# A change to a kernel

A Trainium2 kernel in raw Bass. Each change is traced through the code before it is run; then its result is given, and at the end why.

## The kernel

This version passes the check below. Parts that the changes do not touch are left out, as marked.

~~~python
from contextlib import ExitStack
import concourse.bass as bass
from concourse import mybir
F32 = mybir.dt.float32
F32R = mybir.dt.float32r
BF16 = mybir.dt.bfloat16
I32 = mybir.dt.int32
ALU = mybir.AluOpType
ACT = mybir.ActivationFunctionType
AX = mybir.AxisListType
P = 128
B, T, D = 8, 512, 128
TT = T // P
HEADS, DH = 16, 64
INNER = HEADS * DH
PAIRS = HEADS // 2
NF = 32
E, NSH, TOPK = 8, 2, 2
GROUPS = NSH + E
CAPACITY = -(-5 * B * T * TOPK // (4 * E))
# ... lines 21 to 23 left out
PARTS = 4
# ... lines 25 to 33 left out
class Steps:
    def __init__(self, eng, sem, base=0):
        self.eng, self.sem, self.base, self.n = eng, sem, base, 0
    def mark(self, ins):
        ins.then_inc(self.sem, 1)
        self.n += 1
    def wait(self):
        self.eng.wait_ge(self.sem, self.base + self.n)
    def link(self, ins):
        self.mark(ins)
        self.wait()
def macaron(nc, x, w_gate_up, w_down, gate_t, w_qk, w_v, w_out, b_out, fproj, bproj,
            rope, fourier, consts, consts_b, sel, out):
    with ExitStack() as ctx:
# ... lines 48 to 51 left out
        x_tok = sb("x_tok", [P, B, TT, D])
# ... lines 53 to 56 left out
        gate_w = sb("gate_w", [P, E])
        gate_hi = sb("gate_hi", [P, E], F32R)
        gate_lo = sb("gate_lo", [P, E], F32R)
        qk_hi = sb("qk_hi", [P, PAIRS, PARTS, P], F32R)
        qk_lo = sb("qk_lo", [P, PAIRS, PARTS, P], F32R)
# ... lines 62 to 64 left out
        bo = sb("bo", [P, 1])
        rope_t = sb("rope_t", [P, 2, T])
        fenc = sb("fenc", [P, 2, T])
        ident = sb("ident", [P, P])
        ident_b = sb("ident_b", [P, P], BF16)
        before_b = sb("before_b", [P, P], BF16)
        ones_b = sb("ones_b", [P, P], BF16)
        lower = sb("lower", [P, E, E])
        sel_b = sb("sel_b", [P, E, P], BF16)
        x_hi = sb("x_hi", [P, T], F32R)
        x_lo = sb("x_lo", [P, T], F32R)
# ... lines 76 to 87 left out
        st_qk = work[:, 0:PAIRS * PARTS * P].rearrange("p (a b n) -> p a b n", a=PAIRS, b=PARTS)
# ... lines 89 to 107 left out
        rope_tmp = sb("rope_tmp", [P, PARTS, T])
# ... lines 109 to 115 left out
        fourier_s, fproj_s = work[0:NF, free:free + T], work[0:NF, free + T:free + T + P]
        bproj_s = sb("bproj_s", [P, 1])
        bank = [ctx.enter_context(nc.psum_tensor(f"bank{i}", [P, T], F32)) for i in range(8)]
        in_x, in_ffn, in_att, in_small = sem("in_x"), sem("in_ffn"), sem("in_att"), sem("in_small")
        in_first, in_fourier, in_x0 = sem("in_first"), sem("in_fourier"), sem("in_x0")
        consts_ready = sem("consts_ready")
        w_hi_ready, w_lo_ready = sem("w_hi_ready"), sem("w_lo_ready")
        fenc_ps, fenc_ready = sem("fenc_ps"), sem("fenc_ready")
        dve_step = {ph: sem(f"dve_step_{ph}") for ph in ("setup", "f1", "att", "f2")}
        stored = sem("stored")
        q_split = sem("q_split")
        k_own_low = sem("k_own_low")
        k_far_high = sem("k_far_high")
        block = ctx.enter_context(nc.Block())
# ... lines 130 to 154 stand in the diff
            act.wait_ge(fenc_ps, 1)
            nc.scalar.activation(fenc[:, 1, :], bank[6][:], ACT.Identity, bias=bproj_s[:, 0:1]).then_inc(fenc_ready, 1)
            act.wait_ge(fenc_ready, 1)
            nc.scalar.activation(fenc[:, 0, :], fenc[:, 1, :], ACT.Copy, scale=QSCALE).then_inc(fenc_ready, 1)
        def ffn_weights_high(act):
            act.wait_ge(in_ffn, 32)
            nc.scalar.activation(gu_hi[:].rearrange("p g n -> p (g n)"), st_gu, ACT.Copy).then_inc(w_hi_ready, 1)
            nc.scalar.activation(down_hi[:].rearrange("p g n -> p (g n)"), st_down, ACT.Copy).then_inc(w_hi_ready, 1)
        def setup_dve(dve):
            nc.vector.memset(ones_b[:], 1.0).then_inc(consts_ready, 1)
            nc.vector.memset(comb_t[:], 0.0).then_inc(consts_ready, 1)
        def gate_low(dve):
            dve.wait_ge(w_hi_ready, 1)
            nc.vector.tensor_tensor(gate_lo[:], gate_w[:], gate_hi[:], ALU.subtract).then_inc(w_lo_ready, 1)
        def gate_up_low(dve):
            dve.wait_ge(w_hi_ready, 2)
            nc.vector.tensor_tensor(gu_lo[:].rearrange("p g n -> p (g n)"), st_gu,
                                    gu_hi[:].rearrange("p g n -> p (g n)"), ALU.subtract).then_inc(w_lo_ready, 1)
        def down_low(dve):
            dve.wait_ge(w_hi_ready, 3)
            nc.vector.tensor_tensor(down_lo[:].rearrange("p g n -> p (g n)"), st_down,
                                    down_hi[:].rearrange("p g n -> p (g n)"), ALU.subtract).then_inc(w_lo_ready, 1)
        def setup_pe(pe):
            pe.wait_ge(in_fourier, 48)
            nc.tensor.matmul(bank[6][:], fproj_s, fourier_s, start=True, stop=True).then_inc(fenc_ps, 1)
        def norm_stage(steps, n, xb):
            even, odd = stats[:, :, 0:3], stats[:, :, 3:6]
            steps.wait()
            if n == 0:
                for t in range(TT):
                    steps.mark(nc.vector.bn_stats(stats[:, t, :], xb(t)))
            elif n == 1:
                steps.mark(nc.vector.tensor_tensor(mv[:, :, 0], even[:, :, 1], odd[:, :, 1], ALU.add))
                steps.mark(nc.vector.tensor_tensor(mv[:, :, 1], even[:, :, 1], odd[:, :, 1], ALU.subtract))
                steps.mark(nc.vector.tensor_tensor(ve[:], even[:, :, 2], odd[:, :, 2], ALU.add))
            elif n == 2:
                steps.mark(nc.vector.tensor_scalar(mean[:], mv[:, :, 0], 0.5, None, ALU.mult))
                steps.mark(nc.vector.tensor_scalar(rs[:], ve[:], 1.0 / D, EPS, ALU.mult, ALU.add))
                steps.mark(nc.vector.tensor_tensor(nt[:, 0, :], mv[:, :, 1], mv[:, :, 1], ALU.mult))
            elif n == 3:
                steps.mark(nc.vector.scalar_tensor_tensor(ve[:], nt[:, 0, :], 0.25, rs[:], ALU.mult, ALU.add))
            elif n == 4:
                steps.mark(nc.vector.tensor_scalar(rsi[:], ve[:].bitcast(I32), 1, None, ALU.logical_shift_right))
            elif n == 5:
                steps.mark(nc.vector.tensor_scalar(rs[:].bitcast(I32), rsi[:], -1, RSQRT_MAGIC, ALU.mult, ALU.add))
            elif n < LN_STAGES - 1:
                if n % 3 == 0:
                    steps.mark(nc.vector.tensor_tensor(nt[:, 0, :], ve[:], rs[:], ALU.mult))
                    steps.mark(nc.vector.tensor_scalar(nt[:, 2, :], rs[:], -0.5, None, ALU.mult))
                elif n % 3 == 1:
                    steps.mark(nc.vector.tensor_tensor(nt[:, 1, :], nt[:, 0, :], rs[:], ALU.mult))
                else:
                    steps.mark(nc.vector.scalar_tensor_tensor(rs[:], nt[:, 1, :], -3.0, nt[:, 2, :],
                                                              ALU.add, ALU.mult))
            else:
                for t in range(TT):
                    last = nc.vector.tensor_scalar(xn[:, t, :], xb(t), mean[:, t:t + 1], rs[:, t:t + 1],
                                                   ALU.subtract, ALU.mult)
                    if t < TT - 1:
                        steps.mark(last)
                return last
        def layer_norm(steps, xb):
            for n in range(LN_STAGES):
                last = norm_stage(steps, n, xb)
            return last
        def ffn(tag, last, follow=None):
            s = {n: sem(f"{tag}_{n}") for n in (
                "xn_ready", "xt_ps", "x_hi_ready", "x_lo_ready", "logits_t", "logits_copied", "logits",
                "shifted", "exps", "masks", "pos", "comb_parts", "comb_ps", "comb_ready", "gu_ps", "silu",
                "gated", "weight_ps", "hidden", "hid_hi_ready", "hid_lo_ready", "y_ps", "y_copied",
                "yt_ps", "x_done")}
            G, U, C = (bank[0], bank[1]), (bank[2], bank[3]), (bank[4], bank[5])
            Y, M = bank[6], bank[7]
            YT = C[1]
            M_log = M[:, 0:TT * E]
            M_comb = M[0:SPLIT3 * E, 0:T // 2].bitcast(BF16)
            step_sem, route_sem = dve_step[tag], sem(f"{tag}_route_step")
            x2_hi, x2_lo = q_st[:, 0], q_st[:, 1]
            hid = work[:, 4096 + INNER:4096 + INNER + NH * T].rearrange("p (n t) -> p n t", n=NH)
            y_f, log_t = rope_tmp[:, 0, :], rope_tmp[:, 1, :]
            LAG_Y = 4
# ... lines 236 to 241 stand in the diff
            def groups(eng, step, end):
                for k in range(OPEN):
                    step(0, k, False, True)
                with eng.Fori(0, B - 1) as b:
                    for k in range(OPEN, GROUPS):
                        step(b, k, True, True)
                    for k in range(OPEN):
                        step(b + 1, k, True, True)
                for k in range(OPEN, GROUPS):
                    step(B - 1, k, True, False)
                end(B)
            def group(b, k):
# ... lines 254 to 258 left out
            def pe(pe):
                def front(b):
                    pe.wait_ge(s["xn_ready"], b + 1)
                    for t in range(TT):
                        ins = nc.tensor.transpose(M[:, t * P:(t + 1) * P], xn[:, t, :], ident[:])
                    ins.then_inc(s["xt_ps"], 1)
                def gate(b):
                    pe.wait_ge(s["x_hi_ready"], b + 1)
                    pe.wait_ge(s["x_lo_ready"], b + 1)
                    for n, (w, a) in enumerate(((gate_hi, x2_hi), (gate_hi, x2_lo), (gate_lo, x2_hi))):
                        ins = nc.tensor.matmul(M[0:E, :], w[:], of_batch(a, b), start=(n == 0), stop=(n == 2))
                    ins.then_inc(s["logits_t"], 1)
                def turn_logits(b):
                    pe.wait_ge(s["logits_copied"], b + 1)
                    for t in range(TT):
                        ins = nc.tensor.transpose(M[:, t * P:(t + 1) * P], log_t[:, t * P:(t + 1) * P], ident[:])
                    ins.then_inc(s["logits"], 1)
                def gate_up(b, k, before, more):
                    if k == 0:
                        pe.wait_ge(s["x_lo_ready"], b + 1)
                    for dst, j, read in ((G[k % 2], 0, "silu"), (U[k % 2], GROUPS, "gated")):
# ... lines 280 to 283 left out
                        for n, (w, a) in enumerate(((gu_hi, x2_hi), (gu_lo, x2_hi), (gu_hi, x2_lo))):
# ... lines 285 to 287 left out
                def positions(b):
                    pe.wait_ge(s["masks"], b + 1)
                    nc.tensor.matmul(M_log, before_b[:], mask_b[:].rearrange("p t e -> p (t e)"),
# ... lines 291 to 298 left out
                def combine_t(b):
                    pe.wait_ge(s["comb_parts"], b + 1)
                    for t in range(TT):
                        ins = nc.tensor.transpose(M_comb[:, t * P:(t + 1) * P],
                                                  comb3[:, t, :, :].rearrange("p a e -> p (a e)"), ident_b[:])
                    ins.then_inc(s["comb_ps"], 1)
                def weights(b, k):
# ... lines 306 to 312 left out
                    nc.tensor.matmul(C[k % 2][:], sel_b[:, e, :], comb_t[:],
                                     start=True, stop=True).then_inc(s["weight_ps"], 1)
                def project(b, k, before):
# ... lines 316 to 318 left out
                    for n, (w, a) in enumerate(((down_hi, hid_hi), (down_lo, hid_hi), (down_hi, hid_lo))):
                        ins = nc.tensor.matmul(Y[:], w[:, k, :], a[:, k % 2, :], start=(k == 0 and n == 0),
                                               stop=(k == GROUPS - 1 and n == 2))
                    ins.then_inc(s["y_ps"], 1)
                def transpose_y(b):
                    pe.wait_ge(s["y_copied"], b)
                    pe.wait_ge(s["hidden"], b * E)
                    for t in range(TT):
                        ins = nc.tensor.transpose(YT[:, t * P:(t + 1) * P], y_f[:, t * P:(t + 1) * P], ident[:])
                    ins.then_inc(s["yt_ps"], 1)
                def between(b, k, before, more):
                    if k == GATE_AT and more:
                        gate(b + 1)
                    if k < 2 and before:
                        weights(b - 1, GROUPS + k - 2)
                    if k - 2 >= NSH:
                        weights(b, k - 2)
                    if k == POSITIONS_AT:
                        positions(b)
                    if before or k >= LAG_Y:
# ... lines 339 to 344 stand in the diff
                        transpose_y(b)
                    if follow and not more:
                        follow["tensor"](pe, k)
                    if more:
                        if k == FRONT_AT:
                            front(b + 1)
                        if k == LOGITS_AT:
                            turn_logits(b + 1)
                def end(b):
                    weights(b - 1, GROUPS - 2)
                    weights(b - 1, GROUPS - 1)
                    for k in range(LAG_Y):
                        project(*behind(b, k, LAG_Y), True)
                    transpose_y(b)
                if tag == "f1":
                    pe.wait_ge(in_first, 32)
                    front(0)
# ... lines 362 to 370 stand in the diff
                    front(0)
                    gate(0)
                    turn_logits(0)
                groups(pe, step, end)
            def act(act):
                def x_high(b):
                    act.wait_ge(s["xt_ps"], b + 1)
                    nc.scalar.activation(of_batch(x2_hi, b), M[:], ACT.Copy).then_inc(s["x_hi_ready"], 1)
                def copy_logits(b):
                    act.wait_ge(s["logits_t"], b + 1)
                    nc.scalar.activation(log_t, M[:], ACT.Copy).then_inc(s["logits_copied"], 1)
# ... lines 382 to 398 left out
                def copy_y(b):
                    act.wait_ge(s["y_ps"], b * GROUPS)
                    nc.scalar.activation(y_f, Y[:], ACT.Copy, scale=0.5).then_inc(s["y_copied"], 1)
# ... lines 402 to 423 left out
                if tag == "f1":
# ... lines 425 to 427 left out
                if tag == "f2":
                    act.wait_ge(q_split, B * PAIRS)
                    act.wait_ge(k_own_low, B * PAIRS)
                    act.wait_ge(k_far_high, B * PAIRS)
                groups(act, step, end)
            def dve(dve):
# ... lines 434 to 437 left out
                def x_low(b):
                    dve.wait_ge(s["x_hi_ready"], b + 1)
                    nc.vector.tensor_tensor(of_batch(x2_lo, b), M[:], of_batch(x2_hi, b),
                                            ALU.subtract).then_inc(s["x_lo_ready"], 1)
                def route_stage(n, b):
# ... lines 443 to 454 left out
                    elif n == 4:
                        routed.mark(tt(big(2), big(1), per_e(small_t(2)), ALU.mult))
# ... lines 457 to 461 left out
                    elif n == 6:
                        routed.mark(tt(pair_ge[:], pair_ge[:], lower[:].unsqueeze(1).broadcast_to([P, TT, E, E]),
                                      ALU.mult))
# ... lines 465 to 470 left out
                    elif n == 10:
                        dve.wait_ge(s["masks"], b + 1)
                        routed.mark(tt(big(4), big(2), mask_b[:], ALU.mult))
# ... lines 474 to 481 left out
                    elif n == 14:
                        routed.mark(tt(big(5), big(4), per_e(small_t(5)), ALU.mult))
                    elif n == 15:
                        dve.wait_ge(s["pos"], b + 1)
                        routed.mark(nc.vector.scalar_tensor_tensor(big(6), before_it, float(CAPACITY), big(5),
                                                                  ALU.is_lt, ALU.mult))
# ... lines 488 to 502 left out
                def gated(b, k, before):
# ... lines 504 to 512 left out
                    nc.vector.tensor_tensor(dst, act_g[:, k % 2, :], U[k % 2][:],
                                            ALU.mult).then_inc(s["gated"], 1)
                def weighted(b, k):
# ... lines 516 to 519 left out
                    nc.vector.tensor_tensor(hid[:, k % NH, :], prod[:, k % 2, :], C[k % 2][:],
                                            ALU.mult).then_inc(s["hidden"], 1)
                def residual(b):
                    dve.wait_ge(s["yt_ps"], b)
                    xb = x_tok[:, bass.ds(b - 1, 1), :, :].rearrange("p a t d -> p (a t d)")
                    nc.vector.tensor_tensor(xb, YT[:], xb, ALU.add).then_inc(s["x_done"], 1)
                    dve.wait_ge(s["x_done"], b)
                def norm_and_route(norms, b_norm, routes, b_route):
                    for n in range(max(len(norms), len(routes))):
                        if n < len(routes):
                            route_stage(routes[n], b_route)
                        if n < len(norms):
                            ins = norm_stage(steps, norms[n], x_tile(b_norm & (B - 1)))
                            if ins is not None:
                                ins.then_inc(s["xn_ready"], 1)
                def step(b, k, before, more):
                    if k == 3 and before:
                        residual(b)
                    gated(b, k, before)
                    if k == 0 and before:
# ... lines 540 to 555 stand in the diff
                        follow["low"](dve, b)
                    if follow and not more:
                        follow["vector"](dve, k)
                def end(b):
                    weighted(b - 1, GROUPS - 1)
                    residual(b)
                steps, routed = Steps(dve, step_sem), Steps(dve, route_sem)
                routed.mark(nc.vector.memset(count[:], 0.0))
                routed.mark(nc.vector.memset(count_b[:], 0.0))
                if tag == "f1":
                    dve.wait_ge(in_x0, 16)
                    layer_norm(steps, lambda t: x_tok[:, 0, t, :]).then_inc(s["xn_ready"], 1)
                    gate_low(dve)
                    x_low(0)
# ... lines 570 to 578 stand in the diff
                    route_stage(0, 0)
                    route_stage(1, 0)
                for k in (7, 8, 9):
                    norm_and_route((), 1, ROUTE_EARLY_AT[k], 0)
                for k in range(OPEN):
                    step(0, k, False, True)
                first, first_routed = steps.n, routed.n
                with dve.Fori(0, B - 1) as b:
                    steps = Steps(dve, step_sem, b * LN_STEPS + first)
                    routed = Steps(dve, route_sem, b * ROUTE_STEPS + first_routed)
                    for k in range(OPEN, GROUPS):
                        step(b, k, True, True)
# ... lines 591 to 593 left out
                for k in range(OPEN, GROUPS):
                    step(B - 1, k, True, False)
                end(B)
            def pool(pool):
# ... lines 598 to 605 left out
                with pool.Fori(0, B - 1) as b:
# ... lines 607 to 610 left out
                for k in range(2, GROUPS):
                    hidden_low(B - 1, k, True)
            def sync(sp):
                if last:
                    with sp.Fori(0, B) as b:
                        sp.wait_ge(s["x_done"], b + 1)
                        sp.dma_start(out[bass.ds(b, 1)].rearrange("a (t p) d -> p (a t) d", p=P),
                                     x_tok[:, bass.ds(b, 1)].rearrange("p a t d -> p (a t) d")).then_inc(stored, 16)
                    sp.wait_ge(stored, 16 * B)
            early_steps = []
            def early_norm(dve, n):
                if n == 0:
                    early_steps.append(Steps(dve, step_sem))
# ... lines 624 to 630 stand in the diff
                "v_ps", "v_ready", "scores", "maxes", "probs", "pt_ps", "pt_ready", "o_ps",
                "rec_ready", "rec_t_ps", "rec_t_ready", "rec_ps", "rec_copied", "o_ready",
                "y_ps", "y_copied", "yt_ps", "x_done")}
            S, PT = (bank[0], bank[1]), (bank[2], bank[3])
            O, R, J, Y = bank[4], bank[5], bank[6], bank[7]
            R_t = R[0:SPLIT3 * UNITS, 0:P // 2].bitcast(BF16)
            y_end = prob[:, 0, :]
            rec_t = comb_t[:, 0:P]
            step_sem, pool_step = dve_step["att"], sem("pool_step")
            ORDER = (2, 3, 0, 1)
            OWN = (slice(0, DH), slice(DH, P))
            FAR = (slice(DH, P), slice(0, DH))
            PARTS_AT = {0: (0,), 1: (1,), 2: (2, 3)}
            PART_BANK = (J, R, J, R)
            V_BANK = (Y, O, PT[0], PT[1])
# ... lines 646 to 652 stand in the diff
            REC_STEPS = 5
# ... lines 654 to 670 stand in the diff
                                     scale=QSCALE).then_inc(w_hi_ready, 1)
            def qk_low(dve, b):
                dve.wait_ge(w_hi_ready, b + 4)
                pair = bass.ds(b, 1)
                nc.vector.tensor_tensor(qk_lo[:, pair, 2:4], st_qk[:, pair, 2:4], qk_hi[:, pair, 2:4], ALU.subtract)
                nc.vector.scalar_tensor_tensor(qk_lo[:, pair, 0:2], st_qk[:, pair, 0:2], QSCALE,
                                               qk_hi[:, pair, 0:2], ALU.mult, ALU.subtract).then_inc(w_lo_ready, 1)
            def early_act(act, k):
                if k in (FILL_AT + 1, FILL_AT + 2):
                    cols = slice((k - FILL_AT - 1) * T, (k - FILL_AT) * T)
                    nc.scalar.activation(v_hi[:, cols], st_v[:, cols], ACT.Copy).then_inc(w_hi_ready, 1)
                if k == EARLY_FRONT:
# ... lines 683 to 694 stand in the diff
                    nc.vector.tensor_tensor(v_lo[:, cols], st_v[:, cols], v_hi[:, cols],
                                            ALU.subtract).then_inc(w_lo_ready, 1)
# ... lines 697 to 702 stand in the diff
                with eng.Fori(0, B - 1) as b:
                    for j in range(OPEN, PAIRS):
                        pair(b, j, 2, True)
                    for j in range(OPEN):
                        pair(b + 1, j, 2, True)
                for j in range(OPEN, PAIRS):
                    pair(B - 1, j, 2, False)
                end(B - 1)
            def unit_of(b, j, u):
# ... lines 712 to 718 stand in the diff
                def roped(b, j, i):
                    pe.wait_ge(s["roped"], b * (PAIRS * PARTS) + (j * PARTS + i + 1))
                def project(b, j, i):
                    if i >= 2:
                        roped(b, j, i - 2)
                    for n, (w, a) in enumerate(((qk_hi, x_hi), (qk_lo, x_hi), (qk_hi, x_lo))):
                        ins = nc.tensor.matmul(PART_BANK[i][:], w[:, j % PAIRS, ORDER[i], :], a[:],
                                               start=(n == 0), stop=(n == 2))
                    ins.then_inc(s["qk_ps"], 1)
                def values(b, half, t, to=J):
                    if t and to is J:
                        pe.wait_ge(s["v_ready"], b * (2 * TT) + (half * TT + t))
                    cols = slice(half * T, (half + 1) * T)
                    tok = slice(t * P, (t + 1) * P)
                    for n, (a, w) in enumerate(((x_hi, v_hi), (x_lo, v_hi), (x_hi, v_lo))):
                        ins = nc.tensor.matmul(to[:], a[:, tok], w[:, cols], start=(n == 0), stop=(n == 2))
                    ins.then_inc(s["v_ps"], 1)
                def scores(b, j, u, first):
# ... lines 737 to 743 left out
                    for i, k in enumerate((k_hh, k_ll)):
# ... lines 745 to 747 left out
                def transposes(b, j, u, first=False):
# ... lines 749 to 751 left out
                    for k in range(TT):
                        ins = nc.tensor.transpose(PT[u % 2][:, k * P:(k + 1) * P],
                                                  prob[:, u % NP, k * P:(k + 1) * P], ident[:])
# ... lines 755 to 766 left out
                def transpose_reciprocals(b, j):
                    pe.wait_ge(s["rec_ready"], b * PAIRS + (j + 1))
                    nc.tensor.transpose(R_t, rec3[:, j % 2].rearrange("p a h t -> p (a h t)"), ident_b[:])\
                      .then_inc(s["rec_t_ps"], 1)
                def reciprocals(b, j):
                    pe.wait_ge(s["rec_t_ready"], b * PAIRS + (j + 1))
                    for qt in range(TT):
                        for h in range(2):
                            ins = nc.tensor.matmul(R[h * DH:(h + 1) * DH, qt * P:(qt + 1) * P],
                                                   sel_b[:, h * TT + qt, 0:DH], rec_t, start=True, stop=True)
                    ins.then_inc(s["rec_ps"], 1)
                def project_out(b, j):
                    pe.wait_ge(s["o_ready"], b * PAIRS + (j + 1))
                    j = j % PAIRS
                    nc.tensor.matmul(Y[:], wo[:, j, :], o_t[:, j % 2, :], start=(j == 0),
                                     stop=(j == PAIRS - 1)).then_inc(s["y_ps"], 1)
                def transpose_y(b, y):
                    pe.wait_ge(s["y_copied"], b)
                    for t in range(TT):
                        ins = nc.tensor.transpose(Y[:, t * P:(t + 1) * P], y[:, t * P:(t + 1) * P], ident[:])
                    ins.then_inc(s["yt_ps"], 1)
                def pair(b, j, before, more):
                    nxt = more or j < PAIRS - 1
                    batch_before = not (isinstance(b, int) and b == 0)
                    for u in range(UNITS):
                        scores(b, j, u, before == 0)
                        if nxt:
                            if u == 0 and j == PAIRS - 1:
                                pe.wait_ge(s["x_lo_ready"], b + 2)
# ... lines 796 to 799 left out
                            for i in PARTS_AT.get(u, ()):
                                project(b, j + 1, i)
                        if (j, u) == (FRONT_PAIR, FRONT_UNIT) and more:
                            roped(b, j + 1, 2)
                            front(b + 1)
                        if j in V_PAIR and u in V_AT and (more or j != PAIRS - 1):
                            if u == V_AT[0]:
                                roped(b, j + 1, 2)
# ... lines 808 to 814 left out
                        if before and u == 5:
                            if nxt:
                                roped(b, j + 1, 3)
                            transpose_reciprocals(b, j - 1)
                        if before == 2 and u == 6:
                            if j == 2 and batch_before:
                                pe.wait_ge(s["x_done"], b)
# ... lines 822 to 825 left out
                            transpose_y(b, y_t)
                def end(b):
                    j = PAIRS - 1
                    for u in range(UNITS - LAG, UNITS):
                        transposes(b, j, u)
                    pe.wait_ge(s["rec_copied"], b * PAIRS + j)
                    transpose_reciprocals(b, j)
                    project_out(b, j - 1)
                    for k in range(TT):
                        apply_v(b, j, k)
                    reciprocals(b, j)
                    project_out(b, j)
# ... lines 838 to 848 stand in the diff
            def act(act):
                def x_high(b):
                    act.wait_ge(s["xt_ps"], b + 1)
                    nc.scalar.activation(x_hi[:], J[:], ACT.Copy).then_inc(s["x_hi_ready"], 1)
                def values(b, half, t, of=J):
                    act.wait_ge(s["v_ps"], b * (2 * TT) + (half * TT + t + 1))
                    nc.scalar.activation(v_all[:, t, half * T:(half + 1) * T], of[:], ACT.Copy)\
                      .then_inc(s["v_ready"], 1)
                def exponentials(b, j, u, first):
                    act.wait_ge(s["maxes"], unit_of(b, j, u + 1))
                    if not first or u >= NP:
                        act.wait_ge(s["pt_ps"], unit_of(b, j, u + 1 - NP))
# ... lines 861 to 869 left out
                def far_high(b, j):
                    act.wait_ge(s["added"], b * (2 * PAIRS) + (2 * j + 1))
                    for h in range(2):
                        ins = nc.scalar.activation(k_hh[FAR[h], j % 2, h, :], rope_tmp[OWN[h], 2, :], ACT.Copy)
# ... lines 874 to 877 left out
                def spread_reciprocals(b, j, before):
# ... lines 879 to 881 left out
                    nc.scalar.activation(rec_all[:], R[:], ACT.Copy).then_inc(s["rec_copied"], 1)
                def copy_y(b, to):
                    act.wait_ge(s["y_ps"], b * PAIRS)
                    nc.scalar.activation(to, Y[:], ACT.Identity, bias=bo[:, 0:1]).then_inc(s["y_copied"], 1)
# ... lines 886 to 913 left out
                act.wait_ge(w_lo_ready, W_ALL)
# ... lines 915 to 918 left out
            def dve(dve):
                def x_low(b):
                    dve.wait_ge(s["x_hi_ready"], b + 1)
                    nc.vector.tensor_tensor(x_lo[:], J[:], x_hi[:], ALU.subtract).then_inc(s["x_lo_ready"], 1)
                def rope_part(b, j, i):
                    dve.wait_ge(s["qk_ps"], b * (PAIRS * PARTS) + (j * PARTS + i + 1))
                    nc.vector.tensor_tensor(rope_tmp[:, ORDER[i], :], PART_BANK[i][:], rope_t[:, ORDER[i] % 2, :],
                                            ALU.mult).then_inc(s["roped"], 1)
                def k_own_high(b, j):
                    dve.wait_ge(s["added"], b * (2 * PAIRS) + (2 * j + 1))
                    for h in range(2):
                        ins = nc.vector.tensor_copy(k_hh[OWN[h], j % 2, h, :], rope_tmp[OWN[h], 2, :])
                    ins.then_inc(s["own_high"], 1)
                def k_far_low(b, j):
                    dve.wait_ge(s["own_high"], b * PAIRS + (j + 1))
                    for h in range(2):
                        steps.mark(nc.vector.tensor_tensor(k_ll[FAR[h], j % 2, h, :], rope_tmp[OWN[h], 2, :],
                                                           k_hh[OWN[h], j % 2, h, :], ALU.subtract))
                def q_high(b, j):
                    dve.wait_ge(s["added"], b * (2 * PAIRS) + (2 * j + 2))
                    for h in range(2):
                        steps.mark(nc.vector.tensor_copy(q_st[OWN[h], j % 2, h, :], rope_tmp[OWN[h], 0, :]))
                def q_low(b, j):
                    steps.wait()
                    for h in range(2):
                        ins = nc.vector.tensor_tensor(q_st[FAR[h], j % 2, h, :], rope_tmp[OWN[h], 0, :],
# ... lines 945 to 965 left out
                def normalise(b, j):
                    dve.wait_ge(s["o_ps"], b * PAIRS + (j + 1))
                    dve.wait_ge(s["rec_copied"], b * PAIRS + (j + 1))
                    nc.vector.tensor_tensor(o_t[:, j % 2, :], O[:], rec_all[:], ALU.mult).then_inc(s["o_ready"], 1)
                def residual(b):
                    dve.wait_ge(s["yt_ps"], b)
                    which = slice(b - 1, b) if isinstance(b, int) else bass.ds(b - 1, 1)
                    xb = x_tok[:, which, :, :].rearrange("p a t d -> p (a t d)")
                    nc.vector.tensor_tensor(xb, Y[:], xb, ALU.add).then_inc(s["x_done"], 1)
                    dve.wait_ge(s["x_done"], b)
                def pair(b, j, before, more):
                    nxt = more or j < PAIRS - 1
                    batch_before = not (isinstance(b, int) and b == 0)
                    for u in range(UNITS):
# ... lines 980 to 982 left out
                        if nxt:
                            for i in PARTS_AT.get(u, ()):
                                rope_part(b, j + 1, i)
                            {3: k_own_high, 4: k_far_low, 5: q_high, 6: q_low}.get(u, nothing)(b, j + 1)
# ... lines 987 to 994 left out
                        if more and (j, u) in NORM_AT:
                            ins = norm_stage(steps, NORM_AT.index((j, u)), x_tile(b + 1))
                            if ins is not None:
                                ins.then_inc(s["xn_ready"], 1)
                        if not more and (j, u) in NORM_AT:
                            ffn2["early_norm"](dve, NORM_AT.index((j, u)))
                def end(b):
                    j = PAIRS - 1
                    normalise(b, j - 1)
                    for n in range(REC_STEPS):
                        reciprocals(b, j, n)
# ... lines 1006 to 1014 stand in the diff
                q_high(0, 0)
                q_low(0, 0)
                for j in range(OPEN):
                    pair(0, j, min(j, 2), True)
                first = steps.n
                per = LN_STEPS + (REC_STEPS - 1 + 4) * PAIRS
                with dve.Fori(0, B - 1) as b:
                    steps = Steps(dve, step_sem, b * per + first)
                    for j in range(OPEN, PAIRS):
                        pair(b, j, 2, True)
                    for j in range(OPEN):
                        pair(b + 1, j, 2, True)
                    assert steps.n == per, (steps.n, per)
                steps = Steps(dve, step_sem, (B - 1) * per + first)
                for j in range(OPEN, PAIRS):
                    pair(B - 1, j, 2, False)
                end(B - 1)
            def pool(pool):
                def rotate(g, parity):
                    tmp = lambda part: rope_tmp[:, part, :]
                    steps = Steps(pool, pool_step, g * 3)
                    pool.wait_ge(s["roped"], g * PARTS + 2)
                    steps.link(nc.gpsimd.tensor_tensor(tmp(3), tmp(3), fenc[:, 1, :], ALU.add))
                    nc.gpsimd.tensor_tensor(tmp(2), tmp(2), tmp(3), ALU.add).then_inc(s["added"], 1)
                    pool.wait_ge(s["roped"], g * PARTS + PARTS)
# ... lines 1040 to 1049 left out
                with pool.Fori(0, B * PAIRS // 2) as two:
                    rotate(two * 2, 0)
                    rotate(two * 2 + 1, 1)
            return dict(tensor=pe, scalar=act, vector=dve, gpsimd=pool, x_done=s["x_done"],
                        early=dict(tensor=early_pe, scalar=early_act, vector=early_dve, fill_at=FILL_AT,
                                   high=qk_high, low=qk_low))
        def x_tile(b):
            return lambda t: x_tok[:, bass.ds(b, 1), t, :].rearrange("p a d -> p (a d)")
        att = attention()
        ffn1, ffn2 = ffn("f1", False, follow=att["early"]), ffn("f2", True)
        @block.sync
        def _(sp):
            setup_sync(sp)
            ffn2["sync"](sp)
        @block.scalar
        def _(act):
            setup_act(act)
            ffn1["scalar"](act)
# ... lines 1068 to 1070 left out
        def _(dve):
            setup_dve(dve)
            ffn1["vector"](dve)
# ... lines 1074 to 1076 left out
        def _(pe):
            setup_pe(pe)
            ffn1["tensor"](pe)
# ... lines 1080 to 1082 left out
        def _(pool):
            ffn1["gpsimd"](pool)
            att["gpsimd"](pool)
            ffn2["gpsimd"](pool)
def kernel(L0_attn_x, L0_attn_w_qkv, L0_attn_w_fproj, L0_attn_b_fproj, L0_attn_w_out, L0_attn_b_out,
# ... lines 1088 to 1098 left out
    qk = qk.reshape(PARTS, PAIRS, P, D).transpose(3, 1, 0, 2)
# ... lines 1100 to 1103 left out
    fproj = a(L0_attn_w_fproj).T
# ... lines 1105 to 1109 left out
    rope = np.stack([cos, sin]).astype(np.float32)
    rope = np.concatenate([rope, rope], axis=1).transpose(1, 0, 2)
    nf = np.arange(1, NF // 2 + 1, dtype=np.float32)
    fa = (nf[:, None] * pos[None, :]).astype(np.float64)
    fourier = np.concatenate([np.sin(fa), np.cos(fa)]).astype(np.float32)
    ident = np.eye(P, dtype=np.float32)
    lower = np.zeros((P, P), np.float32)
    lower[:, :E * E] = (np.arange(E)[None, :] < np.arange(E)[:, None]).reshape(-1)
    before = np.triu(np.ones((P, P), np.float32), 1)
    sel = np.zeros((P, E, P), np.float32)
    for r in range(SPLIT3 * E):
        sel[r, r % E] = 1.0
    bf = ml_dtypes.bfloat16
    arrays = {
# ... lines 1124 to 1126 left out
        "gate_t": a(L0_ffn_gate_w).T,
# ... lines 1128 to 1130 left out
        "b_out": a(L0_attn_b_out)[:, None],
        "fproj": np.concatenate([fproj, fproj], axis=1),
        "bproj": np.concatenate([a(L0_attn_b_fproj)] * 2)[:, None],
        "rope": rope.reshape(P, -1),
        "fourier": fourier,
        "consts": np.stack([ident, lower]),
        "consts_b": np.stack([before, ident]).astype(bf),
        "sel": sel.reshape(P, -1).astype(bf),
# ... lines 1139 to 1141 left out
    for name, v in arrays.items():
        v = np.ascontiguousarray(v)
        inputs[f"in_{name}"] = v
        args.append(nc.dram_tensor(f"in_{name}", v.shape, mybir.dt.from_np(v.dtype), kind="ExternalInput").ap())
    out = nc.dram_tensor("out", (B, T, D), F32, kind="ExternalOutput").ap()
# ... lines 1147 to 1149 left out
~~~

## The check

Each version is built for the chip and then run in the instruction-level simulator with its race detector on. The run must end, and the outputs must be finite and agree with the reference within bounds. A version can fail by a data race, a semaphore race, a deadlock, NaN or inf, wrong values, a read of memory that it has not written, or a refusal by the build. The simulator fills memory that was never written with NaN and refuses most reads of bytes that still belong to an earlier tile.

## Change 1, to the kernel above

~~~diff
--- before.py
+++ after.py
@@ -130,25 +130,25 @@
         progs = {e: [] for e in ("sync", "scalar", "vector", "tensor", "gpsimd")}
         def setup_sync(sp):
             sp.dma_start(x_tok[:, 0], x[0].rearrange("(t p) d -> p t d", p=P)).then_inc(in_x0, 16)
+            sp.dma_start(ident[:], consts[0]).then_inc(in_first, 16)
+            sp.dma_start(gate_w[:], gate_t).then_inc(in_first, 16)
             sp.dma_start(st_gu, w_gate_up).then_inc(in_ffn, 16)
+            sp.dma_start(fourier_s, fourier).then_inc(in_fourier, 16)
+            sp.dma_start(fproj_s, fproj).then_inc(in_fourier, 16)
+            sp.dma_start(bproj_s[:], bproj).then_inc(in_fourier, 16)
+            sp.dma_start(lower[:].rearrange("p a b -> p (a b)"), consts[1][:, 0:E * E]).then_inc(in_small, 16)
             sp.dma_start(st_down, w_down).then_inc(in_ffn, 16)
+            sp.dma_start(before_b[:], consts_b[0]).then_inc(in_small, 16)
+            sp.dma_start(ident_b[:], consts_b[1]).then_inc(in_small, 16)
+            sp.dma_start(sel_b[:].rearrange("p e m -> p (e m)"), sel).then_inc(in_small, 16)
             for b in range(1, B):
                 sp.dma_start(x_tok[:, b], x[b].rearrange("(t p) d -> p t d", p=P)).then_inc(in_x, 16)
             sp.dma_start(work[:, 0:PAIRS * PARTS * P], w_qk).then_inc(in_att, 16)
             sp.dma_start(st_v, w_v).then_inc(in_att, 16)
             sp.dma_start(wo[:].rearrange("p g d -> p (g d)"), w_out).then_inc(in_att, 16)
+            sp.dma_start(rope_t[:].rearrange("p a t -> p (a t)"), rope).then_inc(in_att, 16)
+            sp.dma_start(bo[:], b_out).then_inc(in_att, 16)
         def setup_act(act):
-            act.dma_start(ident[:], consts[0]).then_inc(in_first, 16)
-            act.dma_start(gate_w[:], gate_t).then_inc(in_first, 16)
-            act.dma_start(fourier_s, fourier).then_inc(in_fourier, 16)
-            act.dma_start(fproj_s, fproj).then_inc(in_fourier, 16)
-            act.dma_start(bproj_s[:], bproj).then_inc(in_fourier, 16)
-            act.dma_start(before_b[:], consts_b[0]).then_inc(in_small, 16)
-            act.dma_start(ident_b[:], consts_b[1]).then_inc(in_small, 16)
-            act.dma_start(lower[:].rearrange("p a b -> p (a b)"), consts[1][:, 0:E * E]).then_inc(in_small, 16)
-            act.dma_start(sel_b[:].rearrange("p e m -> p (e m)"), sel).then_inc(in_small, 16)
-            act.dma_start(rope_t[:].rearrange("p a t -> p (a t)"), rope).then_inc(in_small, 16)
-            act.dma_start(bo[:], b_out).then_inc(in_small, 16)
             act.wait_ge(in_first, 32)
             nc.scalar.activation(gate_hi[:], gate_w[:], ACT.Copy).then_inc(w_hi_ready, 1)
             act.wait_ge(in_fourier, 48)
@@ -236,6 +236,7 @@
             OPEN = 4
             NORM_EARLY_AT = {5: range(0, 1), 6: range(1, 4), 7: range(4, 7), 8: range(7, 9), 9: range(9, 11)}
             NORM_AT = {0: range(11, 13), 1: range(13, 15), 2: range(15, 16)}
+            NORM_FIRST_AT = {0: range(0, 4), 1: range(4, 10), 2: range(10, 16)}
             ROUTE_EARLY_AT = {6: range(0, 2), 7: range(2, 5), 8: range(5, 6), 9: range(6, 8)}
             ROUTE_AT = {0: range(8, 14), 1: range(14, 20)}
             FRONT_AT, GATE_AT, LOGITS_AT, EXP_AT, POSITIONS_AT, COMBINE_AT = 4, 6, 6, 7, 2, 3
@@ -339,6 +340,8 @@
                         project(*behind(b, k, LAG_Y), before)
                 def step(b, k, before, more):
                     gate_up(b, k, before, more)
+                    if k == LAG_Y - 1 and not before:
+                        pe.wait_ge(w_lo_ready, 3)
                     if k == COMBINE_AT:
                         combine_t(b)
                     if k == 3 and before:
@@ -362,9 +365,9 @@
                     pe.wait_ge(w_lo_ready, 1)
                     gate(0)
                     turn_logits(0)
-                    pe.wait_ge(in_small, 16 * 6)
+                    pe.wait_ge(in_small, 16 * 4)
                     pe.wait_ge(consts_ready, 2)
-                    pe.wait_ge(w_lo_ready, 3)
+                    pe.wait_ge(w_lo_ready, 2)
                     pe.wait_ge(fenc_ready, 1)
                 else:
                     pe.wait_ge(att["x_done"], B)
@@ -540,16 +543,15 @@
                         weighted(b - 1, GROUPS - 1)
                     if k - 1 >= NSH:
                         weighted(b, k - 1)
-                    if k == 0 and not before:
-                        if tag == "f1":
-                            dve.wait_ge(in_x, 16 * (B - 1))
-                        for early in NORM_EARLY_AT:
-                            norm_and_route(NORM_EARLY_AT[early], 1, (), 0)
+                    if k == 0 and not before and tag == "f1":
+                        down_low(dve)
+                        dve.wait_ge(in_x, 16 * (B - 1))
                     if more:
                         if k == FRONT_AT:
                             x_low(b + 1)
                         norm_and_route(NORM_EARLY_AT.get(k, ()), b + 2, ROUTE_EARLY_AT.get(k, ()), b + 1)
-                        norm_and_route(NORM_AT.get(k, ()), b + 1, ROUTE_AT.get(k, ()), b)
+                        norm_and_route((NORM_AT if before else NORM_FIRST_AT).get(k, ()), b + 1,
+                                       ROUTE_AT.get(k, ()), b)
                     if k == COMBINE_AT - 1:
                         combine_ready(b, before)
                     if follow and k == follow["fill_at"]:
@@ -570,9 +572,8 @@
                     gate_up_low(dve)
                     route_stage(0, 0)
                     route_stage(1, 0)
-                    down_low(dve)
-                    dve.wait_ge(in_small, 16 * 6)
-                    dve.wait_ge(w_lo_ready, 3)
+                    dve.wait_ge(in_small, 16 * 4)
+                    dve.wait_ge(w_lo_ready, 2)
                 else:
                     steps.n = LN_STEPS
                     x_low(0)
@@ -624,7 +625,8 @@
                 ins = norm_stage(early_steps[0], n, lambda t: x_tok[:, 0, t, :])
                 if ins is not None:
                     ins.then_inc(s["xn_ready"], 1)
-            return dict(tensor=pe, scalar=act, vector=dve, gpsimd=pool, sync=sync, early_norm=early_norm, x_done=s["x_done"])
+            return dict(tensor=pe, scalar=act, vector=dve, gpsimd=pool, sync=sync, early_norm=early_norm, x_done=s["x_done"],
+                        xn_ready=s["xn_ready"])
         def attention():
             s = {n: sem(f"att_{n}") for n in (
                 "xn_ready", "xt_ps", "x_hi_ready", "x_lo_ready", "qk_ps", "roped", "added", "own_high",
@@ -646,7 +648,6 @@
             PV_AT = {3: 0, 4: 1, 5: 2, 7: 3}
             V_AT = (3, 4, 5, 6)
             V_PAIR = {PAIRS - 1: 0, 2: 1}
-            OPEN_AT = 4
             OPEN = 3
             FRONT_PAIR, FRONT_UNIT = PAIRS - 2, 4
             NORM_AT = [(j, u) for j in range(OPEN, FRONT_PAIR) for u in (1, 3, 5, 6, 7)] + [(FRONT_PAIR, 1)]
@@ -654,17 +655,25 @@
             nothing = lambda b, j: None
             W_ALL = 3 + PAIRS + 2
             FILL_AT = 5
-            EARLY_NORM = {4: range(0, 4), 5: range(4, 7), 6: range(7, 11), 7: range(11, 16)}
-            EARLY_FRONT = 8
-            early_steps = []
+            EARLY_FRONT = 5
+            EARLY_PARTS = {7: 0, 8: 1}
             def early_pe(pe, k):
+                if k in EARLY_PARTS:
+                    i = EARLY_PARTS[k]
+                    pe.wait_ge(w_lo_ready, 4)
+                    pe.wait_ge(s["x_lo_ready"], 1)
+                    if i:
+                        pe.wait_ge(s["roped"], i)
+                    for n, (w, a) in enumerate(((qk_hi, x_hi), (qk_lo, x_hi), (qk_hi, x_lo))):
+                        ins = nc.tensor.matmul(Y[:], w[:, 0, ORDER[i], :], a[:], start=(n == 0), stop=(n == 2))
+                    ins.then_inc(s["qk_ps"], 1)
                 if k == EARLY_FRONT:
-                    pe.wait_ge(s["xn_ready"], 1)
+                    pe.wait_ge(ffn1["xn_ready"], B + 1)
                     for t in range(TT):
                         ins = nc.tensor.transpose(Y[:, t * P:(t + 1) * P], xn[:, t, :], ident[:])
                     ins.then_inc(s["xt_ps"], 1)
             def qk_high(act, b):
-                act.wait_ge(in_att, 48)
+                act.wait_ge(in_att, 16 * 5)
                 pair = bass.ds(b, 1)
                 nc.scalar.activation(qk_hi[:, pair, 2:4], st_qk[:, pair, 2:4], ACT.Copy)
                 nc.scalar.activation(qk_hi[:, pair, 0:2], st_qk[:, pair, 0:2], ACT.Copy,
@@ -683,12 +692,6 @@
                     act.wait_ge(s["xt_ps"], 1)
                     nc.scalar.activation(x_hi[:], Y[:], ACT.Copy).then_inc(s["x_hi_ready"], 1)
             def early_dve(dve, k):
-                if k == OPEN_AT:
-                    early_steps.append(Steps(dve, step_sem))
-                for n in EARLY_NORM.get(k, ()):
-                    ins = norm_stage(early_steps[0], n, lambda t: x_tok[:, 0, t, :])
-                    if ins is not None:
-                        ins.then_inc(s["xn_ready"], 1)
                 if k in (FILL_AT + 1, FILL_AT + 2):
                     cols = slice((k - FILL_AT - 1) * T, (k - FILL_AT) * T)
                     dve.wait_ge(w_hi_ready, 3 + PAIRS + k - FILL_AT)
@@ -697,6 +700,11 @@
                 if k == EARLY_FRONT:
                     dve.wait_ge(s["x_hi_ready"], 1)
                     nc.vector.tensor_tensor(x_lo[:], Y[:], x_hi[:], ALU.subtract).then_inc(s["x_lo_ready"], 1)
+                if k in EARLY_PARTS:
+                    i = EARLY_PARTS[k]
+                    dve.wait_ge(s["qk_ps"], i + 1)
+                    nc.vector.tensor_tensor(rope_tmp[:, ORDER[i], :], Y[:], rope_t[:, ORDER[i] % 2, :],
+                                            ALU.mult).then_inc(s["roped"], 1)
             def pairs(eng, pair, end):
                 for j in range(OPEN):
                     pair(0, j, min(j, 2), True)
@@ -712,7 +720,7 @@
                 return b * (PAIRS * UNITS) + (j * UNITS + u)
             def pe(pe):
                 def front(b):
-                    pe.wait_ge(s["xn_ready"], b + 1)
+                    pe.wait_ge(s["xn_ready"], b)
                     for t in range(TT):
                         ins = nc.tensor.transpose(J[:, t * P:(t + 1) * P], xn[:, t, :], ident[:])
                     ins.then_inc(s["xt_ps"], 1)
@@ -838,11 +846,10 @@
                     transpose_y(b + 1, y_end)
                 pe.wait_ge(w_lo_ready, W_ALL)
                 pe.wait_ge(s["x_lo_ready"], 1)
-                for i in range(PARTS):
-                    if i == 1:
+                for i in range(len(EARLY_PARTS), PARTS):
+                    if PART_BANK[i] is R:
                         pe.wait_ge(ffn1["x_done"], B)
                     project(0, 0, i)
-                roped(0, 0, 2)
                 for t in range(TT):
                     values(0, 0, t, V_BANK[t])
                 pairs(pe, pair, end)
@@ -1006,9 +1013,8 @@
                     normalise(b, j)
                     residual(b + 1)
                 assert len(NORM_AT) == LN_STAGES
-                steps = early_steps[0]
-                dve.wait_ge(w_lo_ready, W_ALL)
-                for i in range(PARTS):
+                steps = Steps(dve, step_sem)
+                for i in range(len(EARLY_PARTS), PARTS):
                     rope_part(0, 0, i)
                 k_own_high(0, 0)
                 k_far_low(0, 0)
~~~

### Trace

1. The diff, in order.
   - `setup_act` DMAs move to the sync queue. `in_small` now counts 4 DMAs (`lower`, `before_b`, `ident_b`, `sel_b`) and `in_att` counts 5 (`rope_t` and `bo` join it).
   - `NORM_FIRST_AT` is added for the first batch's steps.
   - PE waits `w_lo_ready` 3 inside `step`; its start waits become `in_small` 64 and `w_lo_ready` 2.
   - DVE: `down_low` moves into step (0, 0); the block of early norms goes; the waits become 64 and 2.
   - `ffn` exports `xn_ready`.
   - Attention: its own early norm goes, `EARLY_FRONT` becomes 5, and parts 0 and 1 of pair 0 are projected early into `Y` (bank 7).
   - `qk_high` waits `16 * 5`; `front(b)` waits `xn_ready` at `b`.
   - The attention prologues of PE and DVE start at part 2. `roped(0, 0, 2)`, the DVE wait on `W_ALL` and the old step counter are removed.

2. DMA counts. `in_first` reaches 32, `in_fourier` 48, `in_ffn` 32, `in_small` 64, `in_att` 80. Each printed wait on them asks for the full total, so no partial DMA count is trusted. The Trainium skill's DMA page says only the full count means the data landed. The sync queue has no wait among these DMAs, so nothing blocks there.

3. Who covers `rope_t` and `bo` now? ACT waits 80 in `qk_high`. DVE reads `rope_t` after `qk_low`, which waits `w_hi_ready` at b+4, signalled after that ACT wait. ACT reads `bo` in `copy_y`, later in its own program. Both moved reads are covered.

4. `down_low`. DVE increments `w_lo_ready` in the order gate (1), gate-up (2), down (3). `gated(0, 0, ...)` now precedes `down_low`. PE first reads `down_lo` in `project` at k = 4; PE's `step(0, 3, False, True)` waits 3 before that. DVE reaches `down_low` after `gated(0,0)`, which needs only PE's gate-up of k = 0. There is no cycle, and in f2 the wait is already met.

5. Could `gated(0,0)` overwrite staging that `down_low` still reads? `hid` starts at column 4096 + 1024 = 5120 of `work`. `w_qk` fills 0 to 4096. The places of `st_gu`, `st_down`, `act_g`, `prod` and the value of `NH` are in left-out lines. The retained wait for 2 covers `st_gu` if `hid` lies over it. No printed line shows an overlap with `st_down`; this stays an open risk, not a finding.

6. Norm of batch 1. `NORM_FIRST_AT` gives stages 0–3, 4–9, 10–15 at k = 0, 1, 2: all 16 once, after the wait on `in_x`. From the loop on, 0–10 run at k = 5..9 for b + 2 and 11–15 at the next k = 0..2. `steps.n` at the end of the opening is two norms' worth, the same as before, so the loop base is unchanged. The write of `xn` for batch 1 follows `x_low(0)`, which followed PE's transposes through ACT.

7. `ffn1["xn_ready"]` at B + 1 = 9: batch 0 gives 1, batch 1 gives 2, and the loop trips 0..6 give 3..9. On trip 6, `b + 2` = 8 and `8 & 7` = 0, so the ninth norm is of `x_tok[:, 0]`. `residual(1)` updated that slice at step (1, 3) and waited `x_done`. So `xn` holds exactly attention's first input, and no later f1 norm overwrites it.

8. Bank 7 at k = 5. It is f1's `M`. In the last batch `positions` runs at k = 2 and `combine_t` at k = 3. Is DVE done reading `M_comb`? The first routed `weights(7, 2)` is issued at k = 4; its waits are left out, but its operand `comb_t` is what comes from that copy. In ordinary trips `front` rewrites `M` at k = 4, one step earlier than this new use. With `more` false there is no `front`, `gate` or `turn_logits`, so bank 7 is free.

9. Cycle test for step 7 of f1.
   - PE step 5 transposes; ACT makes `x_hi`. DVE step 5 runs `weighted(7,4)`, needing `weights(7,4)` inside PE's step 6, then `x_lo`.
   - PE step 7 waits `x_lo_ready` 1 only after its own gate-up: satisfied by DVE step 5.
   - DVE step 7 needs `weights(7,6)`, issued within PE's gate-up of step 8, then `qk_ps` 1, then increments `roped` to 1. PE step 8 waits `roped` 1 after that gate-up.
   - DVE step 8 needs `weights(7,7)` in PE step 9, after PE's step-8 early part. No loop closes.

10. Operands of the early parts. `w_lo_ready` 4 means `qk_low` for pair 0 is finished, which is the pair read (`w[:, 0, ...]`). The destinations are `rope_tmp` slots 2 and 3; f1's `y_f` and `log_t` are slots 0 and 1, so nothing is trampled. Part 1 overwrites `Y` only after `roped` 1. The Pool may start `rotate(0, 0)` at `roped` 2; it touches slots 3 and 2 and `fenc`, and PE's start had waited `fenc_ready` 1 for `fenc[:, 1]`.

11. PE's attention start. Part 2 goes to `J` (bank 6, f1's `Y`): `transpose_y` had waited `y_copied`. Part 3 goes to `R` (bank 5, f1's `YT`): `PART_BANK[i] is R` brings the wait on `x_done` B. Its `roped` wait is 2, so DVE has left bank 7 before `values` writes `V_BANK[0] = Y`. Banks 2, 3 and 4 are covered by `x_done`.

12. Does losing `roped(0, 0, 2)` expose `J`? The next write is `project(0, 1, 0)`, after `scores(0, 0, 0)`. Those scores need q, which follows `q_high`, `added` 2 and thus `roped` 4. The exact waits of `scores` are left out, but its operands impose that chain.

13. Losing DVE's `W_ALL` wait: DVE's first attention operation waits `qk_ps` 3, which PE signals after its own wait on `W_ALL`. The order survives transitively.

14. Attention counters. The early parts supply `qk_ps` and `roped` 1 and 2; the prologue continues at 3. The first norm inside attention is batch 1's, giving `xn_ready` 1, and `front(1)` waits 1. A fresh `Steps` at zero matches a semaphore that f1 no longer increments, and the per-trip assertion is unaffected.

15. Weighing: every count and bank handover printed closes. The riskiest new access is PE's early projection into bank 7 and DVE's write of `rope_tmp`, closed by `x_lo_ready` 1, the `roped` wait and the slots 2 and 3. The residual doubt is the unseen staging layout around `down_low`. The version is expected to pass.

Verdict before the run: it passes the check (chance of passing: 82 in 100).

### Result

The version passed the check.

## Why change 1 passed

A near version deadlocked:

~~~text
DeadlockException: Deadlock detected!
simulate(): machine quiescent with 11 timeline(s) still parked — deadlock:
  Core 0: DVE waits for ACT, ACT waits for PE, PE waits for DVE.
  The program has branches, so an instruction said to be still to come may never run.
  Core 0: DVE is stuck at I-1638 (TensorTensor, kernel.py:514): f1_silu (Sem162) is 0 and must be >= 1. ACT I-117 (Activation, kernel.py:390) would add 1, but ACT is stuck at it; 19 more instructions would add to it.
[cut]
~~~

From that version to this one:

~~~diff
--- before.py
+++ after.py
@@ -341,4 +341,6 @@
                 def step(b, k, before, more):
                     gate_up(b, k, before, more)
+                    if k == LAG_Y - 1 and not before:
+                        pe.wait_ge(w_lo_ready, 3)
                     if k == COMBINE_AT:
                         combine_t(b)
@@ -366,5 +368,5 @@
                     pe.wait_ge(in_small, 16 * 4)
                     pe.wait_ge(consts_ready, 2)
-                    pe.wait_ge(w_lo_ready, 3)
+                    pe.wait_ge(w_lo_ready, 2)
                     pe.wait_ge(fenc_ready, 1)
                 else:
~~~

DVE now runs `down_low(dve)` inside its first step, after `gated(b, k, before)`. The third `w_lo_ready` increment therefore comes after DVE's first gating, which waits on ACT's `f1_silu`, and that in turn needs PE's first gate-up matmuls.

The near version kept `pe.wait_ge(w_lo_ready, 3)` before `groups(pe, step, end)`. PE stopped before its first gate-up, ACT could not issue its first `f1_silu` increment, and DVE stopped in `gated` before reaching `down_low`. The message gives this cycle: DVE waits for ACT, ACT for PE, PE for DVE, with `f1_silu` at 0 where 1 is needed. The part printed here does not name PE's wait. The two differing hunks pin it.

The passing version asks for 2 before the loop, which gate and gate-up lows supply. It asks for 3 after the gate-up of k = 3 under `if k == LAG_Y - 1 and not before:`. Project first runs at k = 4, so `down_lo` is still ordered before its first read. In the original kernel `down_low` ran before DVE's steps, so the early wait for 3 was harmless there.

The deciding rule comes from the code: an engine's wait must not precede, in its program, work that the awaited increment depends on.

On a chip. No chip run of this version is shown, and a pass in the simulator leaves that open.

The trace in hindsight. Step 4 decided it: it placed the wait for 3 in PE's `step(0, 3, False, True)`, before the first `project`, and found no cycle. One phrase there is false: "which needs only PE's gate-up of k = 0". `gated` also needs ACT's `f1_silu` to reach 1, as the message shows; the conclusion survives. Step 15 ranked the bank 7 projection as riskiest, while the run of the near version broke at the wait of step 4. Steps 5, 8, 9 and 12 lean on left-out lines: the staging layout, the waits in `weights`, the place of `between` in `gate_up`, and the waits in `scores`. The pass settles step 5's overlap doubt for the checker only.

To carry over. When a producer is moved later in one engine's program, trace what it now waits for, and check that each consumer's wait stands after the work which feeds that chain and still before the first read.
